# A change to a kernel

A Trainium2 kernel in Tile for eight cores. Each change is traced through the code before it is run; then its result is given, and at the end why.

## The inputs

From the reference program:

~~~python
kernel_name = 'mk_conv_preact_d2_conv_nchw32_4fd965'
def setup_float32(seed: int = 0):
    np.random.seed(seed)
    _w = jnp.asarray
    def _rec_inputs():
        import jax
        import jax.numpy as jnp
        _gk = jax.random.key(0)
        x = -0.00033 + 1 * jax.random.normal(jax.random.fold_in(_gk, 1), (8, 32, 252, 252), jnp.float32)
        return x
    x = _rec_inputs()
    def _L0_conv_setup():
        import jax, jax.numpy as jnp
        import numpy as np
        key = jax.random.key(0)
        k1, k2 = jax.random.split(key)
        x = jax.random.normal(k1, (8, 32, 252, 252), dtype=jnp.float32)
        weight = jax.random.normal(k2, (32, 32, 5, 5), dtype=jnp.float32)
        return {'x': x, 'weight': weight}
    _L0_conv_all = _L0_conv_setup()
    _L0_conv_in = {k: v for k, v in _L0_conv_all.items() if k in ('weight', )}
    del _L0_conv_all
    def _L1_conv_setup():
        import jax, jax.numpy as jnp
        import numpy as np
        key = jax.random.key(0)
        k1, k2 = jax.random.split(key)
        x = jax.random.normal(k1, (8, 32, 252, 252), dtype=jnp.float32)
        weight = jax.random.normal(k2, (32, 32, 5, 5), dtype=jnp.float32)
        return {'x': x, 'weight': weight}
    _L1_conv_all = _L1_conv_setup()
    _L1_conv_in = {k: v for k, v in _L1_conv_all.items() if k in ('weight', )}
    del _L1_conv_all
    return {
        "x": x,
        "L0_conv_weight": _L0_conv_in["weight"],
        "L1_conv_weight": _L1_conv_in["weight"],
    }
def setup_inputs():
    return {k: jnp.asarray(v).astype(jnp.bfloat16) for k, v in setup_float32(0).items()}
~~~

## The kernel

This version passes the check below.

~~~python
import numpy as np
import concourse.bass as bass
import concourse.tile as tile
from concourse import mybir
from concourse.libnrt import (
    PhysicalAddress,
    get_dma_mask_from_physical,
    logical_to_physical_core_id,
)
BF = mybir.dt.bfloat16
F32 = mybir.dt.float32
ALU = mybir.AluOpType
ACTF = mybir.ActivationFunctionType
GROUPS = [list(range(8))]
NIMG, C, H, W = 8, 32, 252, 252
EPS = 1e-5
def input_shard_spec():
    return {}
def _tables():
    selm = np.zeros((8, 128, 2, 4, 16), np.float32)
    for k in range(8):
        own = range(32 * k, min(32 * k + 32, H))
        for layer, off in ((0, -2), (1, -1)):
            for bi, blocks in enumerate(([0], [1, 2, 3, 4, 5, 6], [7], [8])):
                for s in range(4):
                    inside = (32 * k + off + 4 * blocks[0] + s) in own
                    if inside:
                        for c in range(32):
                            selm[k, s * 32 + c, layer, bi, c // 2] = 1.0
    sel2 = np.zeros((128, 16), np.float32)
    for p in range(128):
        sel2[p, (p % 32) // 2] = 1.0 / (2 * H * W)
    eq = np.zeros((2, 2, 128), np.float32)
    eq[0, 0] = 1.0
    eq[1, 1] = 1.0
    ident = np.tile(np.eye(32, dtype=np.float32), (1, 4))
    idm = np.zeros((128, 4, 128), np.float32)
    for o in range(32):
        for r in range(4):
            for s in range(4):
                a = 1.0 if s == r + 1 else 0.0
                b = 1.0 if (s == 0 and r == 3) else 0.0
                for m, v in enumerate((a, (a + b) / 2, (a - b) / 2, b)):
                    idm[s * 32 + o, m, r * 32 + o] = v
    core = np.zeros((8, 128, 2), np.int32)
    core[0, :, 0] = 1
    core[7, :, 1] = 1
    return selm, sel2, eq, ident, idm, core
def kernel(tc, ins, outs):
    nc = tc.nc
    x, w0, w1 = ins["x"], ins["L0_conv_weight"], ins["L1_conv_weight"]
    out = outs[0]
    Pool, SP = mybir.EngineType.Pool, mybir.EngineType.SP
    selm_np, sel2_np, eq_np, ident_np, idm_np, core_np = _tables()
    d_selm = nc.inline_tensor(selm_np.reshape(8, 128, 128))
    d_sel2 = nc.inline_tensor(sel2_np)
    d_eq = nc.inline_tensor(eq_np)
    d_ident = nc.inline_tensor(ident_np)
    d_idm = nc.inline_tensor(idm_np)
    d_core = nc.inline_tensor(core_np)
    from contextlib import ExitStack
    with ExitStack() as es:
        cst = es.enter_context(tc.sbuf_pool(name="cst", bufs=1))
        tp = es.enter_context(tc.sbuf_pool(name="tp", bufs=2))
        vp = es.enter_context(tc.sbuf_pool(name="vp", bufs=2))
        wp = es.enter_context(tc.sbuf_pool(name="wp", bufs=3))
        ep = es.enter_context(tc.sbuf_pool(name="ep", bufs=2))
        op = es.enter_context(tc.sbuf_pool(name="op", bufs=2))
        sp = es.enter_context(tc.sbuf_pool(name="sp", bufs=3))
        rb = es.enter_context(tc.sbuf_pool(name="rb", bufs=2))
        ps = es.enter_context(tc.psum_pool(name="ps", bufs=6))
        ps2 = es.enter_context(tc.psum_pool(name="ps2", bufs=2))
        dr = es.enter_context(tc.tile_pool(name="dr", bufs=3, space=bass.MemoryType.DRAM))
        pid = nc.sync.partition_id()
        e7 = nc.sync.snap(pid // 7)
        e0 = nc.sync.snap((7 - pid) // 7)
        k32 = nc.sync.snap(pid * 32)
        wraw = cst.tile([32, 2, 800], BF, name="wraw")
        nc.scalar.dma_start(out=wraw[:, 0, :], in_=w0[:, :, :, :].rearrange("o i a b -> o (i a b)"))
        ident_f = cst.tile([32, 128], F32, name="ident_f")
        nc.scalar.dma_start(out=ident_f[:], in_=d_ident[:, :])
        selm = cst.tile([128, 2, 4, 16], F32, name="selm")
        nc.sync.dma_start(out=selm[:].rearrange("p a b c -> p (a b c)"), in_=d_selm[bass.ds(pid, 1), :, :].rearrange("o p f -> (o p) f"))
        corem = cst.tile([128, 2], mybir.dt.int32, name="corem")
        nc.sync.dma_start(out=corem[:], in_=d_core[bass.ds(pid, 1), :, :].rearrange("o p f -> (o p) f"))
        nc.scalar.dma_start(out=wraw[:, 1, :], in_=w1[:, :, :, :].rearrange("o i a b -> o (i a b)"))
        idm_f = cst.tile([128, 4, 128], F32, name="idm_f")
        nc.scalar.dma_start(out=idm_f[:], in_=d_idm[:, :, :])
        sel2 = cst.tile([128, 1, 16], F32, name="sel2")
        nc.scalar.dma_start(out=sel2[:, 0, :], in_=d_sel2[:, :])
        eq = cst.tile([2, 2, 128], F32, name="eq")
        nc.scalar.dma_start(out=eq[:], in_=d_eq[:, :, :])
        xt = cst.tile([128, NIMG, 10, 256], BF, name="xt")
        def load_interior(b):
            src = x[b, :, bass.ds(k32 + 2, 24), :].rearrange("c (j q) w -> q c j w", q=4)
            for s in range(4):
                nc.sync.dma_start(out=xt[32 * s : 32 * s + 32, b, 1:7, 1:253], in_=src[s])
        delta0 = {(0, 0): 4, (0, 1): 2}
        delta7 = {(7, 2): -2, (7, 3): -4, (8, 0): -252}
        for s in range(4):
            if s:
                delta7[(8, s)] = -254
            delta7[(9, s)] = -254
        def load_edges(b0, b1):
            for j in (0, 7, 8, 9):
                for s in range(4):
                    row = k32 + (4 * j + s - 2)
                    if (j, s) in delta0:
                        row = row + e0 * delta0[(j, s)]
                    if (j, s) in delta7:
                        row = row + e7 * delta7[(j, s)]
                    row = (row + 504) % 252
                    nc.sync.dma_start(
                        out=xt[32 * s : 32 * s + 32, b0:b1, j, 1:253],
                        in_=x[b0:b1, :, bass.ds(row, 1), :].rearrange("b c o w -> c (b o) w"),
                    )
        load_interior(0)
        load_edges(0, 2)
        load_interior(1)
        load_interior(2)
        load_edges(2, 8)
        for b in range(3, NIMG):
            load_interior(b)
        ident = cst.tile([32, 128], BF, name="ident")
        nc.vector.tensor_copy(ident[:], ident_f[:])
        idm = cst.tile([128, 4, 128], BF, name="idm")
        nc.vector.tensor_copy(idm[:], idm_f[:])
        m16 = cst.tile([128, 2, 252], mybir.dt.uint16, name="m16")
        nc.gpsimd.memset(m16[:], 0)
        for q in range(2):
            nc.vector.tensor_scalar(m16[:, q, :], m16[:, q, :], corem[:, q : q + 1], None, ALU.add)
        wb = cst.tile([128, 2, 4, 640], BF, name="wb")
        nc.gpsimd.memset(wb[:, :, 0, :], 0.0)
        nc.gpsimd.memset(wb[:, :, 3, :], 0.0)
        for l in range(2):
            wv = wraw[:, l, :].rearrange("o (i t) -> o i t", t=25)
            ta = ps.tile([128, 512], F32, name="strm")
            tb = ps.tile([128, 512], F32, name="strm")
            for t in range(25):
                src = wv[:, :, (t % 5) * 5 + t // 5]
                dst = ta[0:32, t * 32 : t * 32 + 32] if t < 15 else tb[0:32, (t - 15) * 32 : (t - 15) * 32 + 32]
                nc.tensor.matmul(dst, lhsT=src, rhs=ident[:, 0:32], start=True, stop=True)
            wt = cst.tile([32, 800], BF, name=f"wt{l}")
            nc.vector.tensor_copy(wt[:, 0:480], ta[0:32, 0:480])
            nc.scalar.copy(wt[:, 480:800], tb[0:32, 0:320])
            tc_ = ps.tile([128, 512], F32, name="strm")
            td = ps.tile([128, 512], F32, name="strm")
            nc.tensor.matmul(tc_[:, 0:480], lhsT=ident[:], rhs=wt[:, 0:480], start=True, stop=True)
            nc.tensor.matmul(td[:, 0:320], lhsT=ident[:], rhs=wt[:, 480:800], start=True, stop=True)
            wl = cst.tile([128, 5, 160], BF, name=f"wl{l}")
            nc.vector.tensor_copy(wl[:, 0:3, :], tc_[:, 0:480].rearrange("p (b f) -> p b f", b=3))
            nc.scalar.copy(wl[:, 3:5, :], td[:, 0:320].rearrange("p (b f) -> p b f", b=2))
            for s in range(4):
                p = slice(32 * s, 32 * s + 32)
                na = (s + 1) * 32
                nb = (4 - s) * 32
                wbA = wb[p, l, 0, :].rearrange("p (b f) -> p b f", b=5)
                wbB = wb[p, l, 3, :].rearrange("p (b f) -> p b f", b=5)
                nc.vector.tensor_copy(wbA[:, :, 0:na], wl[p, :, 160 - na : 160])
                nc.vector.tensor_copy(wbB[:, :, 128 - nb : 128], wl[p, :, 0:nb])
            nc.vector.tensor_tensor(wb[:, l, 1, :], wb[:, l, 0, :], wb[:, l, 3, :], ALU.add)
            nc.vector.tensor_tensor(wb[:, l, 2, :], wb[:, l, 0, :], wb[:, l, 3, :], ALU.subtract)
            nc.vector.tensor_scalar(wb[:, l, 1:3, :], wb[:, l, 1:3, :], 0.5, None, ALU.mult)
        def halo(eng, v):
            eng.tensor_copy(v[:, :, 0:1], v[:, :, 2:3])
            eng.tensor_copy(v[:, :, 253:254], v[:, :, 251:252])
            eng.tensor_copy(v[:, :, 254:255], v[:, :, 250:251])
            eng.tensor_copy(v[:, :, 255:256], v[:, :, 3:4])
        def stats(v, st):
            for bi, (j0, j1) in enumerate(((0, 1), (1, 7), (7, 8), (8, 9))):
                junk = ep.tile([128, 6, 252], BF, name="junk")
                nc.scalar.activation(junk[:, 0 : j1 - j0, :], v[:, j0:j1, 1:253], ACTF.Copy, accum_out=st[:, bi, 0:1])
                junk = ep.tile([128, 6, 252], BF, name="junk")
                nc.scalar.activation(junk[:, 0 : j1 - j0, :], v[:, j0:j1, 1:253], ACTF.Square, accum_out=st[:, bi, 1:2])
        def exchange(sta, la, stb, lb):
            pst = ps2.tile([128, 128], F32, name="pst")
            for q, (st, l) in enumerate(((sta, la), (stb, lb))):
                for bi in range(4):
                    nc.tensor.matmul(pst[0:2, q * 16 : q * 16 + 16], lhsT=st[:, bi, :], rhs=selm[:, l, bi, :], start=(bi == 0), stop=(bi == 3))
            mine = sp.tile([2, 32], F32, name="mine")
            nc.vector.tensor_copy(mine[:], pst[0:2, 0:32])
            every = sp.tile([2, 8, 32], F32, name="every")
            with tc.collective(replica_groups=GROUPS, shared_outs=[every[:]], sems=1, alternate_barrier_sems=True) as cc:
                n = cc.remote_dma_broadcast_einops(every[:], mine[:], remote_sem=cc.sems[0], repeat="R p f -> S p R f")
                cc.wait_inc(cc.sems[0], n, acquire=[every[:]])
            tot = sp.tile([2, 32], F32, name="tot")
            nc.vector.tensor_reduce(tot[:], every[:].rearrange("q r f -> q f r"), mybir.AxisListType.X, ALU.add)
            bc = ps2.tile([128, 128], F32, name="pst")
            for q in range(2):
                nc.tensor.matmul(bc[:, q * 32 : q * 32 + 32], lhsT=eq[:, q, :], rhs=tot[:], start=True, stop=True)
            tmp = sp.tile([128, 4, 16], F32, name="tmp")
            nc.vector.tensor_tensor(tmp[:], bc[:, 0:64].rearrange("p (a g) -> p a g", g=16), sel2[:].broadcast_to([128, 4, 16]), ALU.mult)
            mv = sp.tile([128, 4], F32, name="mv")
            nc.vector.tensor_reduce(mv[:], tmp[:], mybir.AxisListType.X, ALU.add)
            nsq = sp.tile([128, 2], F32, name="nsq")
            nc.vector.scalar_tensor_tensor(nsq[:], mv[:, 0:2], -1.0, mv[:, 0:2], ALU.mult, ALU.mult)
            nc.vector.tensor_tensor(nsq[:], nsq[:], mv[:, 2:4], ALU.add)
            nc.vector.tensor_scalar(nsq[:], nsq[:], 0.0, EPS, ALU.max, ALU.add)
            rs = sp.tile([128, 2], F32, name="rs")
            nc.scalar.activation(nsq[:], nsq[:], ACTF.Sqrt)
            nc.vector.reciprocal(rs[:], nsq[:])
            return [(mv[:, q : q + 1], rs[:, q : q + 1]) for q in range(2)]
        def weights(l, mean, rstd):
            ws = wp.tile([128, 4, 640], BF, name="ws")
            nc.vector.tensor_scalar(ws[:].rearrange("p m f -> p (m f)"), wb[:, l].rearrange("p m f -> p (m f)"), rstd, None, ALU.mult)
            nc.vector.scalar_tensor_tensor(ws[:, :, 384:512], wb[:, l, :, 384:512], rstd, idm[:], ALU.mult, ALU.add)
            hl = sp.tile([128, 2], BF, name="hl")
            nc.vector.tensor_copy(hl[:, 0:1], mean)
            nc.vector.tensor_tensor(hl[:, 1:2], mean, hl[:, 0:1], ALU.subtract)
            bp = ps2.tile([128, 128], F32, name="pst")
            wv = ws[:].rearrange("p m (b f) -> p m b f", b=5)
            for b in range(5):
                nc.tensor.matmul(bp[:, 0:2], lhsT=wv[:, 1, b, :], rhs=hl[:], start=(b == 0), stop=(b == 4))
            bias = sp.tile([128, 3], F32, name="bias")
            hs = sp.tile([128, 1], F32, name="hs")
            nc.vector.tensor_reduce(hs[:], bp[:, 0:2], mybir.AxisListType.X, ALU.add)
            nc.vector.scalar_tensor_tensor(bias[:, 0:1], hs[:], -2.0, mean, ALU.mult, ALU.add)
            nc.vector.tensor_scalar(bias[:, 1:2], bias[:, 0:1], -1.0, None, ALU.mult)
            nc.vector.tensor_scalar(bias[:, 2:3], bias[:, 0:1], 2.0, None, ALU.mult)
            return wv, bias
        def products(wv, t, mats, t0, nt):
            res = {}
            for m in mats:
                strm = ps.tile([128, 512], F32, name="strm")
                for b in range(5):
                    nc.tensor.matmul(
                        strm[:, 0 : nt * 252],
                        lhsT=wv[:, m, b, :],
                        rhs=t[:, m, t0 : t0 + nt, 4 - b : 256 - b],
                        start=(b == 0),
                        stop=(b == 4),
                    )
                res[m] = strm[:, 0 : nt * 252].rearrange("p (t w) -> p t w", t=nt)
            return res
        def evac3(res, bias, nt, dst):
            c2 = ep.tile([128, 2, 252], F32, name="c2")
            e = ep.tile([128, 2, 252], F32, name="e")
            nc.scalar.activation(c2[:, 0:nt], res[2], ACTF.Identity, bias=bias[:, 1:2])
            nc.vector.scalar_tensor_tensor(e[:, 0:nt], c2[:, 0:nt], bias[:, 2:3], res[1], ALU.add, ALU.add)
            nc.vector.tensor_tensor(dst(1), res[1], c2[:, 0:nt], ALU.subtract)
            nc.vector.tensor_tensor(dst(0), res[0], e[:, 0:nt], ALU.add)
            nc.vector.tensor_tensor(dst(2), res[3], e[:, 0:nt], ALU.add)
        def layer0(b, mean, rstd):
            wv, bias = weights(0, mean, rstd)
            v = xt[:, b]
            t = tp.tile([128, 4, 3, 256], BF, name="t")
            va = v[:, 0:9, :].rearrange("p (t i) w -> p i t w", i=3)
            v0, v1, v2 = va[:, 0], va[:, 1], va[:, 2]
            v3 = v[:, 1:10, :].rearrange("p (t i) w -> p i t w", i=3)[:, 2]
            nc.gpsimd.tensor_tensor(t[:, 1], v1, v2, ALU.add)
            nc.gpsimd.tensor_tensor(t[:, 2], v2, v1, ALU.subtract)
            nc.gpsimd.tensor_tensor(t[:, 0], v0, v2, ALU.subtract)
            nc.gpsimd.tensor_tensor(t[:, 3], v3, v1, ALU.subtract)
            y = vp.tile([128, 9, 256], BF, name="y")
            yv = y[:].rearrange("p (t i) w -> p i t w", i=3)
            for t0, nt in ((0, 2), (2, 1)):
                res = products(wv, t, (2, 1, 0, 3), t0, nt)
                evac3(res, bias, nt, lambda i: yv[:, i, t0 : t0 + nt, 1:253])
            nc.vector.copy_predicated(y[0:32, 0, 1:253], m16[64:96, 0, :], y[64:96, 0, 1:253])
            nc.vector.copy_predicated(y[32:64, 7, 1:253], m16[96:128, 1, :], y[96:128, 6, 1:253])
            nc.vector.copy_predicated(y[64:96, 7, 1:253], m16[64:96, 1, :], y[64:96, 6, 1:253])
            nc.vector.copy_predicated(y[96:128, 7, 1:253], m16[32:64, 1, :], y[32:64, 8, 1:253])
            halo(nc.vector, y)
            return y
        def layer1(b, v, mean, rstd):
            wv, bias = weights(1, mean, rstd)
            t = tp.tile([128, 4, 3, 256], BF, name="t")
            va = v[:, 0:6, :].rearrange("p (t i) w -> p i t w", i=3)
            v0, v1, v2 = va[:, 0], va[:, 1], va[:, 2]
            v3 = v[:, 1:7, :].rearrange("p (t i) w -> p i t w", i=3)[:, 2]
            nc.vector.tensor_tensor(t[:, 2, 0:2], v2, v1, ALU.subtract)
            nc.vector.tensor_tensor(t[:, 1, 0:2], v1, v2, ALU.add)
            nc.vector.tensor_tensor(t[:, 0, 0:2], v0, v2, ALU.subtract)
            nc.vector.tensor_tensor(t[:, 3, 0:2], v3, v1, ALU.subtract)
            nc.vector.tensor_tensor(t[:, 1, 2], v[:, 7], v[:, 7], ALU.add)
            nc.vector.tensor_tensor(t[:, 0, 2], v[:, 6], v[:, 7], ALU.subtract)
            nc.vector.tensor_tensor(t[:, 3, 2], v[:, 8], v[:, 7], ALU.subtract)
            o = op.tile([128, 8, 252], BF, name="o")
            ov = o[:, 0:6, :].rearrange("p (t i) w -> p i t w", i=3)
            res = products(wv, t, (2, 1, 0, 3), 0, 2)
            evac3(res, bias, 2, lambda i: ov[:, i])
            res = products(wv, t, (1, 0, 3), 2, 1)
            c1 = ep.tile([128, 2, 252], F32, name="c2")
            nc.scalar.activation(c1[:, 0:1], res[1], ACTF.Identity, bias=bias[:, 0:1])
            nc.vector.tensor_tensor(o[:, 6:7], res[0], c1[:, 0:1], ALU.add)
            nc.vector.tensor_tensor(o[:, 7:8], res[3], c1[:, 0:1], ALU.add)
            return o
        def gather(img, o):
            st = dr.tile([128, 2016], BF, name="st")
            sv = st[:].rearrange("(c q) f -> c (q f)", q=4).rearrange("c (g r w) -> r c g w", r=4, w=252)
            for r in range(4):
                nc.sync.dma_start(out=sv[r], in_=o[r * 32 : r * 32 + 32])
            recv = rb.tile([128, 8, 2016], BF, name="recv")
            with tc.collective(replica_groups=GROUPS, shared_outs=[recv[:]], sems=1, alternate_barrier_sems=True) as cc:
                for arm in tc.SwitchCoreId([Pool, SP], n=128):
                    me = arm.logical % 8
                    base = arm.logical - me
                    def ph(r):
                        return logical_to_physical_core_id(base + r, 0, trn_type="TRN2")
                    if me != 0:
                        t = PhysicalAddress.from_phys(ph(0))
                        mask = get_dma_mask_from_physical(arm.pa.phys, ph(0))
                        cc.remote_dma(recv[:, me, :], st[:], remote_sem=cc.sems[0], pid=t.pnc, routing_id=t.rid, dma_engine_mask=mask)
                    else:
                        cc.wait_entry_barrier(synchronizes=[recv[:]])
                        tot = sum(bin(get_dma_mask_from_physical(ph(s), ph(0))).count("1") for s in range(1, 8))
                        cc.wait_inc(cc.sems[0], tot, acquire=[recv[:]])
                        for r in range(4):
                            nc.sync.dma_start(out=out[img, :, 0:32, :].rearrange("c (g r) w -> r c g w", r=4)[r], in_=o[r * 32 : r * 32 + 32])
                        for k in range(1, 7):
                            nc.sync.dma_start(out=out[img, :, 32 * k : 32 * k + 32, :].rearrange("c (q h) w -> c q (h w)", q=4), in_=recv[:, k, :])
                        last = out[img, :, 224:252, :].rearrange("c h w -> c (h w)")
                        rv = recv[:, 7, :].rearrange("(c q) f -> q c f", q=4)
                        for q in range(4):
                            n = 2016 if q < 3 else 1008
                            nc.sync.dma_start(out=last[:, 2016 * q : 2016 * q + n], in_=rv[q, :, 0:n])
        xst = {}
        def xstats(b):
            halo(nc.gpsimd, xt[:, b])
            xst[b] = sp.tile([128, 4, 2], F32, name="xst")
            stats(xt[:, b], xst[b])
        xstats(0)
        xstats(1)
        gn0, gn1, ys = {}, {}, {}
        gn0[0], gn0[1] = exchange(xst[0], 0, xst[1], 0)
        def do0(b):
            ys[b] = layer0(b, *gn0[b])
            yst = sp.tile([128, 4, 2], F32, name="yst")
            stats(ys[b], yst)
            if b + 2 < NIMG:
                xstats(b + 2)
                gn1[b], gn0[b + 2] = exchange(yst, 1, xst[b + 2], 0)
            else:
                gn1[b], _ = exchange(yst, 1, yst, 1)
        def do1(b):
            gather(b, layer1(b, ys[b], *gn1[b]))
        do0(0)
        do0(1)
        for b in range(NIMG):
            do1(b)
            if b + 2 < NIMG:
                do0(b + 2)
~~~

## The check

Each version is built for the chip and then run in the instruction-level simulator with its race detector on. The run must end, and the outputs must be finite and agree with the reference within bounds. A version can fail by a data race, a semaphore race, a deadlock, NaN or inf, wrong values, a read of memory that it has not written, or a refusal by the build. The simulator fills memory that was never written with NaN and refuses most reads of bytes that still belong to an earlier tile. Tile gives a tile its slot at its first write; tiles of one tag take their slots in the order in which the code first writes them, while other ready work may be reordered; a deadlock over slots is found when the kernel is built.

## Change 1, to the kernel above

~~~diff
--- before.py
+++ after.py
@@ -14,19 +14,19 @@
 GROUPS = [list(range(8))]
 NIMG, C, H, W = 8, 32, 252, 252
 EPS = 1e-5
+TAPS = (0, 1, 2, 4, 3)
 def input_shard_spec():
     return {}
 def _tables():
-    selm = np.zeros((8, 128, 2, 4, 16), np.float32)
+    selm = np.zeros((8, 128, 2, 3, 16), np.float32)
     for k in range(8):
-        own = range(32 * k, min(32 * k + 32, H))
         for layer, off in ((0, -2), (1, -1)):
-            for bi, blocks in enumerate(([0], [1, 2, 3, 4, 5, 6], [7], [8])):
-                for s in range(4):
-                    inside = (32 * k + off + 4 * blocks[0] + s) in own
-                    if inside:
-                        for c in range(32):
-                            selm[k, s * 32 + c, layer, bi, c // 2] = 1.0
+            for s in range(4):
+                for c in range(32):
+                    p = s * 32 + c
+                    selm[k, p, layer, 0, c // 2] = 1.0
+                    selm[k, p, layer, 1, c // 2] = -1.0 if 32 * k + off + s < 0 else 0.0
+                    selm[k, p, layer, 2, c // 2] = 1.0 if 32 * k + off + 28 + s < H else 0.0
     sel2 = np.zeros((128, 16), np.float32)
     for p in range(128):
         sel2[p, (p % 32) // 2] = 1.0 / (2 * H * W)
@@ -52,7 +52,7 @@
     out = outs[0]
     Pool, SP = mybir.EngineType.Pool, mybir.EngineType.SP
     selm_np, sel2_np, eq_np, ident_np, idm_np, core_np = _tables()
-    d_selm = nc.inline_tensor(selm_np.reshape(8, 128, 128))
+    d_selm = nc.inline_tensor(selm_np.reshape(8, 128, 96))
     d_sel2 = nc.inline_tensor(sel2_np)
     d_eq = nc.inline_tensor(eq_np)
     d_ident = nc.inline_tensor(ident_np)
@@ -79,7 +79,7 @@
         nc.scalar.dma_start(out=wraw[:, 0, :], in_=w0[:, :, :, :].rearrange("o i a b -> o (i a b)"))
         ident_f = cst.tile([32, 128], F32, name="ident_f")
         nc.scalar.dma_start(out=ident_f[:], in_=d_ident[:, :])
-        selm = cst.tile([128, 2, 4, 16], F32, name="selm")
+        selm = cst.tile([128, 2, 3, 16], F32, name="selm")
         nc.sync.dma_start(out=selm[:].rearrange("p a b c -> p (a b c)"), in_=d_selm[bass.ds(pid, 1), :, :].rearrange("o p f -> (o p) f"))
         corem = cst.tile([128, 2], mybir.dt.int32, name="corem")
         nc.sync.dma_start(out=corem[:], in_=d_core[bass.ds(pid, 1), :, :].rearrange("o p f -> (o p) f"))
@@ -91,10 +91,10 @@
         eq = cst.tile([2, 2, 128], F32, name="eq")
         nc.scalar.dma_start(out=eq[:], in_=d_eq[:, :, :])
         xt = cst.tile([128, NIMG, 10, 256], BF, name="xt")
-        def load_interior(b):
+        def load_interior(b, eng=None):
             src = x[b, :, bass.ds(k32 + 2, 24), :].rearrange("c (j q) w -> q c j w", q=4)
             for s in range(4):
-                nc.sync.dma_start(out=xt[32 * s : 32 * s + 32, b, 1:7, 1:253], in_=src[s])
+                (eng or nc.sync).dma_start(out=xt[32 * s : 32 * s + 32, b, 1:7, 1:253], in_=src[s])
         delta0 = {(0, 0): 4, (0, 1): 2}
         delta7 = {(7, 2): -2, (7, 3): -4, (8, 0): -252}
         for s in range(4):
@@ -125,7 +125,7 @@
         nc.vector.tensor_copy(ident[:], ident_f[:])
         idm = cst.tile([128, 4, 128], BF, name="idm")
         nc.vector.tensor_copy(idm[:], idm_f[:])
-        m16 = cst.tile([128, 2, 252], mybir.dt.uint16, name="m16")
+        m16 = cst.tile([128, 2, 128], mybir.dt.int32, name="m16")
         nc.gpsimd.memset(m16[:], 0)
         for q in range(2):
             nc.vector.tensor_scalar(m16[:, q, :], m16[:, q, :], corem[:, q : q + 1], None, ALU.add)
@@ -137,7 +137,7 @@
             ta = ps.tile([128, 512], F32, name="strm")
             tb = ps.tile([128, 512], F32, name="strm")
             for t in range(25):
-                src = wv[:, :, (t % 5) * 5 + t // 5]
+                src = wv[:, :, (t % 5) * 5 + TAPS[t // 5]]
                 dst = ta[0:32, t * 32 : t * 32 + 32] if t < 15 else tb[0:32, (t - 15) * 32 : (t - 15) * 32 + 32]
                 nc.tensor.matmul(dst, lhsT=src, rhs=ident[:, 0:32], start=True, stop=True)
             wt = cst.tile([32, 800], BF, name=f"wt{l}")
@@ -167,16 +167,18 @@
             eng.tensor_copy(v[:, :, 254:255], v[:, :, 250:251])
             eng.tensor_copy(v[:, :, 255:256], v[:, :, 3:4])
         def stats(v, st):
-            for bi, (j0, j1) in enumerate(((0, 1), (1, 7), (7, 8), (8, 9))):
-                junk = ep.tile([128, 6, 252], BF, name="junk")
-                nc.scalar.activation(junk[:, 0 : j1 - j0, :], v[:, j0:j1, 1:253], ACTF.Copy, accum_out=st[:, bi, 0:1])
-                junk = ep.tile([128, 6, 252], BF, name="junk")
-                nc.scalar.activation(junk[:, 0 : j1 - j0, :], v[:, j0:j1, 1:253], ACTF.Square, accum_out=st[:, bi, 1:2])
-        def exchange(sta, la, stb, lb):
+            for bi, (j0, j1) in enumerate(((0, 7), (0, 1), (7, 8))):
+                n = j1 - j0
+                junk = ep.tile([128, 7, 252], BF, name="junk")
+                nc.scalar.activation(junk[:, 0:n, :], v[:, j0:j1, 1:253], ACTF.Square, accum_out=st[:, bi, 1:2])
+                junk2 = ep.tile([128, 7, 252], BF, name="junk2")
+                nc.vector.tensor_scalar(junk2[:, 0:n, :], v[:, j0:j1, 1:253], 1.0, 0.0, ALU.mult, ALU.add, accum_out=st[:, bi, 0:1])
+        def exchange(*sts):
             pst = ps2.tile([128, 128], F32, name="pst")
-            for q, (st, l) in enumerate(((sta, la), (stb, lb))):
-                for bi in range(4):
-                    nc.tensor.matmul(pst[0:2, q * 16 : q * 16 + 16], lhsT=st[:, bi, :], rhs=selm[:, l, bi, :], start=(bi == 0), stop=(bi == 3))
+            for q in range(2):
+                st, l = sts[min(q, len(sts) - 1)]
+                for bi in range(3):
+                    nc.tensor.matmul(pst[0:2, q * 16 : q * 16 + 16], lhsT=st[:, bi, :], rhs=selm[:, l, bi, :], start=(bi == 0), stop=(bi == 2))
             mine = sp.tile([2, 32], F32, name="mine")
             nc.vector.tensor_copy(mine[:], pst[0:2, 0:32])
             every = sp.tile([2, 8, 32], F32, name="every")
@@ -202,8 +204,9 @@
             return [(mv[:, q : q + 1], rs[:, q : q + 1]) for q in range(2)]
         def weights(l, mean, rstd):
             ws = wp.tile([128, 4, 640], BF, name="ws")
-            nc.vector.tensor_scalar(ws[:].rearrange("p m f -> p (m f)"), wb[:, l].rearrange("p m f -> p (m f)"), rstd, None, ALU.mult)
-            nc.vector.scalar_tensor_tensor(ws[:, :, 384:512], wb[:, l, :, 384:512], rstd, idm[:], ALU.mult, ALU.add)
+            nc.vector.tensor_scalar(ws[:, :, 512:640], wb[:, l, :, 512:640], rstd, None, ALU.mult)
+            nc.vector.tensor_scalar(ws[:, :, 0:512], wb[:, l, :, 0:512], rstd, None, ALU.mult)
+            nc.gpsimd.tensor_tensor(ws[:, :, 512:640], ws[:, :, 512:640], idm[:], ALU.add)
             hl = sp.tile([128, 2], BF, name="hl")
             nc.vector.tensor_copy(hl[:, 0:1], mean)
             nc.vector.tensor_tensor(hl[:, 1:2], mean, hl[:, 0:1], ALU.subtract)
@@ -226,7 +229,7 @@
                     nc.tensor.matmul(
                         strm[:, 0 : nt * 252],
                         lhsT=wv[:, m, b, :],
-                        rhs=t[:, m, t0 : t0 + nt, 4 - b : 256 - b],
+                        rhs=t[:, m, t0 : t0 + nt, 4 - TAPS[b] : 256 - TAPS[b]],
                         start=(b == 0),
                         stop=(b == 4),
                     )
@@ -256,11 +259,12 @@
             for t0, nt in ((0, 2), (2, 1)):
                 res = products(wv, t, (2, 1, 0, 3), t0, nt)
                 evac3(res, bias, nt, lambda i: yv[:, i, t0 : t0 + nt, 1:253])
-            nc.vector.copy_predicated(y[0:32, 0, 1:253], m16[64:96, 0, :], y[64:96, 0, 1:253])
-            nc.vector.copy_predicated(y[32:64, 7, 1:253], m16[96:128, 1, :], y[96:128, 6, 1:253])
-            nc.vector.copy_predicated(y[64:96, 7, 1:253], m16[64:96, 1, :], y[64:96, 6, 1:253])
-            nc.vector.copy_predicated(y[96:128, 7, 1:253], m16[32:64, 1, :], y[32:64, 8, 1:253])
             halo(nc.vector, y)
+            yi = y[:].rearrange("p a b -> p (a b)").bitcast(mybir.dt.int32).rearrange("p (a b) -> p a b", a=9)
+            nc.vector.copy_predicated(yi[0:32, 0], m16[64:96, 0, :], yi[64:96, 0])
+            nc.vector.copy_predicated(yi[32:64, 7], m16[96:128, 1, :], yi[96:128, 6])
+            nc.vector.copy_predicated(yi[64:96, 7], m16[64:96, 1, :], yi[64:96, 6])
+            nc.vector.copy_predicated(yi[96:128, 7], m16[32:64, 1, :], yi[32:64, 8])
             return y
         def layer1(b, v, mean, rstd):
             wv, bias = weights(1, mean, rstd)
@@ -288,8 +292,6 @@
         def gather(img, o):
             st = dr.tile([128, 2016], BF, name="st")
             sv = st[:].rearrange("(c q) f -> c (q f)", q=4).rearrange("c (g r w) -> r c g w", r=4, w=252)
-            for r in range(4):
-                nc.sync.dma_start(out=sv[r], in_=o[r * 32 : r * 32 + 32])
             recv = rb.tile([128, 8, 2016], BF, name="recv")
             with tc.collective(replica_groups=GROUPS, shared_outs=[recv[:]], sems=1, alternate_barrier_sems=True) as cc:
                 for arm in tc.SwitchCoreId([Pool, SP], n=128):
@@ -298,15 +300,17 @@
                     def ph(r):
                         return logical_to_physical_core_id(base + r, 0, trn_type="TRN2")
                     if me != 0:
+                        for r in range(4):
+                            nc.sync.dma_start(out=sv[r], in_=o[r * 32 : r * 32 + 32])
                         t = PhysicalAddress.from_phys(ph(0))
                         mask = get_dma_mask_from_physical(arm.pa.phys, ph(0))
                         cc.remote_dma(recv[:, me, :], st[:], remote_sem=cc.sems[0], pid=t.pnc, routing_id=t.rid, dma_engine_mask=mask)
                     else:
+                        for r in range(4):
+                            nc.sync.dma_start(out=out[img, :, 0:32, :].rearrange("c (g r) w -> r c g w", r=4)[r], in_=o[r * 32 : r * 32 + 32])
                         cc.wait_entry_barrier(synchronizes=[recv[:]])
                         tot = sum(bin(get_dma_mask_from_physical(ph(s), ph(0))).count("1") for s in range(1, 8))
                         cc.wait_inc(cc.sems[0], tot, acquire=[recv[:]])
-                        for r in range(4):
-                            nc.sync.dma_start(out=out[img, :, 0:32, :].rearrange("c (g r) w -> r c g w", r=4)[r], in_=o[r * 32 : r * 32 + 32])
                         for k in range(1, 7):
                             nc.sync.dma_start(out=out[img, :, 32 * k : 32 * k + 32, :].rearrange("c (q h) w -> c q (h w)", q=4), in_=recv[:, k, :])
                         last = out[img, :, 224:252, :].rearrange("c h w -> c (h w)")
@@ -317,21 +321,24 @@
         xst = {}
         def xstats(b):
             halo(nc.gpsimd, xt[:, b])
-            xst[b] = sp.tile([128, 4, 2], F32, name="xst")
+            xst[b] = sp.tile([128, 3, 2], F32, name="xst")
             stats(xt[:, b], xst[b])
+        gn0, gn1, ys = {}, {}, {}
         xstats(0)
+        (gn0[0],) = exchange((xst[0], 0))[:1]
         xstats(1)
-        gn0, gn1, ys = {}, {}, {}
-        gn0[0], gn0[1] = exchange(xst[0], 0, xst[1], 0)
+        (gn0[1],) = exchange((xst[1], 0))[:1]
         def do0(b):
+            more = b + 2 < NIMG
+            if more:
+                xstats(b + 2)
             ys[b] = layer0(b, *gn0[b])
-            yst = sp.tile([128, 4, 2], F32, name="yst")
+            yst = sp.tile([128, 3, 2], F32, name="yst")
             stats(ys[b], yst)
-            if b + 2 < NIMG:
-                xstats(b + 2)
-                gn1[b], gn0[b + 2] = exchange(yst, 1, xst[b + 2], 0)
-            else:
-                gn1[b], _ = exchange(yst, 1, yst, 1)
+            got = exchange((yst, 1), *([(xst[b + 2], 0)] if more else []))
+            gn1[b] = got[0]
+            if more:
+                gn0[b + 2] = got[1]
         def do1(b):
             gather(b, layer1(b, ys[b], *gn1[b]))
         do0(0)
~~~

### Trace

1. The diff in order.
 - `TAPS = (0, 1, 2, 4, 3)`: new column-tap order.
 - `selm` goes from four to three blocks, with weights 1, -1/0 and 1/0; `d_selm` becomes [8,128,96].
 - `load_interior` gains `eng=None`.
 - `m16` becomes int32 [128,2,128].
 - The transposes take tap `TAPS[t // 5]`.
 - `stats` has three ranges; ScalarE squares, VectorE sums through `accum_out`; new tag `junk2`.
 - `exchange` takes one or two pairs.
 - `weights` adds `idm` at 512:640 on GpSimd.
 - `products` indexes with `TAPS[b]`.
 - `layer0` runs `halo` first, then int32 predicated copies.
 - `gather` moves the writes of `st` into the arms with `me != 0`, and core 0's `out` rows before the barrier wait.
 - The first exchange is split; `xstats(b + 2)` precedes `layer0(b)`.

2. Does the tap order agree at all three places? Block t//5 of `wt`, `wl` and `wb` now holds column `TAPS[t//5]`. `products` reads `4 - TAPS[b] : 256 - TAPS[b]`. For b=0 that is 4:256; for b=2, 2:254; for b=3 the tap is 4 and the window 0:252; for b=4 the tap is 3 and the window 1:253. The residual stood at block 3, columns 384:512, window 1:253; it now stands at 512:640, block 4, same window. The five bias matmuls sum all blocks, so order does not matter there. The places agree.

3. Does the three-block mask count each row once? Block range 0:7 with weight 1 covers local rows 32k+off to 32k+off+27, and block 7 adds four more.
 - Layer 0, off=-2: k=0 gives -2..29, and the -1 weights on block 0 for s=0,1 leave 0..29. k=1 gives 30..61. k=7 gives 222..249, plus 250 and 251 because 250+s < 252 for s=0,1.
 - Layer 1, off=-1: k=0 gives 0..30, k=1 gives 31..62, k=7 gives 223..250 plus 251.
 Both are exact partitions of 0..251. The borrowed rows are true data: `xt` block 0 of core 1 loads rows 30..33, and `y` row 32k-1 already serves layer 1. The substituted `y` row on core 0 is added and subtracted again, leaving only fp32 rounding.

4. Are all bytes of `st` [128,3,2] written before the matmuls? bi=0,1,2 write column 1 from ScalarE and column 0 from VectorE, and the three matmuls read `st[:, bi, :]`. `start` is at 0 and `stop` at 2. The q=1 group starts after q=0 has finished, so the has_written clear over the bank harms nothing; the Trainium skill's PSUM page says only bits are cleared, not data. The `tensor_scalar` takes multiply by 1.0, add 0.0; its accumulator with ALU.add is a sum, in fp32 `st`. VectorE has an accumulator output form of this instruction.

5. Does `exchange` with one pair leave holes? `sts[min(q, len(sts) - 1)]` repeats the only pair, so columns 0:32 of `pst` are filled. At b=6 and 7, `got[0]` is used alone. The first two calls take `[:1]` and unpack one. Legal.

6. Do the extra exchanges break slot lifetimes in `sp` (bufs=3)? `mv` and `rs` go: Ea slot 0, Eb slot 1, do0(0) slot 2, do0(1) slot 0 again. Ea's `gn0[0]` is last read in `layer0(0)`, written earlier in the code. do0(2) takes slot 1, whose `gn0[1]` was read by `layer0(1)`. do0(3) takes slot 2: `gn1[0]` was read in do1(0), `gn0[2]` in do0(2). At the end, do0(7) takes the slot of do0(4), whose `gn1[4]` was read by do1(4) and `gn0[6]` by do0(6). No reader follows its successor's first write. `xst` of image 3 reuses image 0's slot, read by Ea. `y` keeps its two-slot order.

7. Space in bytes per partition: `cst` 67168, `tp` 12288, `vp` 9216, `wp` 15360, `ep` (3528+3528+2016+2016)*2 = 22176, `op` 8064, `sp` about 5376, `rb` 64512. The sum is about 204160 against about 212,800 usable, leaving some 8.6 KB. It fits.

8. Are the int32 predicated copies right? `y` has 2304 bf16 per partition, 1152 words, nine rows of 128; `m16[.., 128]` matches. Evacuation writes columns 1:253 of all nine rows, and `halo` then writes 0 and 253..255, so all words are written. Copying a whole row carries its already correct halo, equal to recomputing it. Sources keep their order: row 7 targets read rows 6 and 8, never row 7. The mask and source partitions match (64:96 with 64:96, 96:128 with 96:128, 32:64 with 32:64), one quadrant each. Could int32 pass through fp32 and lose bits? The VectorE page describes reinterpreting bf16 as INT32 for a copy as the same bytes; for the predicated form the Trainium skill does not say. It remains a risk. The mask itself is 0+0 or 0+1, exact.

9. `weights`: both `tensor_scalar` writes cover 0:640, then GpSimd adds `idm` [128,4,128] in place, all in SBUF. GpSimd never touches PSUM here. The tile's tracked accesses order VectorE, GpSimd and then the matmuls. Double bf16 rounding of the diagonal is small beside the bf16 output.

10. `gather`: does `remote_dma` read `st` before it lands? In an arm with `me != 0`, four SP DMAs write `sv[r]`, jointly all of `st`; the remote DMA then reads `st[:]`, a tracked read-after-write within the arm. Core 0 never reads `st`. Core 0's early DMAs read `o` and write rows 0:32 of `out`, disjoint from the later rows 32:252, and need no barrier. The arm already held SP DMAs from `o`, so such accesses are traced there. First write of `st` inside an arm: each image's `st` is written and read within its own switch, so no cycle shows.

11. Could Pool stall in a circle, now that `weights` needs it? The arm for image b needs `o` from `layer1(b)`, whose Pool add precedes it; later adds wait on earlier exchanges through `rstd`, in the same order on all cores. No cycle appears.

12. Weighing: no certain fault was found. The riskiest new access is the read of `st` by `remote_dma` after in-arm writes, closed by the four `sv[r]` DMAs in the same arm; the int32 predicated copy comes next. The forecast is a pass.

Verdict before the run: it passes the check (chance of passing: 71 in 100).

### Result

The version passed the check.

## Why change 1 passed

A near version read memory that it had not written, or went out of bounds:

~~~text
concourse.bass_interp.WorkerFailure: Worker process crashed during simulation: 1 (exit code 1), 2 (exit code 1), 3 (exit code 1), 4 (exit code 1), 5 (exit code 1), 6 (exit code 1), 7 (exit code 1), 8 (exit code 1)
Worker 1 raised RuntimeError: Attempt to read data for sbuf tensor y_458 (id: 62) accessed memory that's partially uninitialized
(The other workers' errors are in this exception's `raised`, and on stderr.)
~~~

From that version to this one:

~~~diff
--- before.py
+++ after.py
@@ -260,4 +260,5 @@
                 res = products(wv, t, (2, 1, 0, 3), t0, nt)
                 evac3(res, bias, nt, lambda i: yv[:, i, t0 : t0 + nt, 1:253])
+            halo(nc.vector, y)
             yi = y[:].rearrange("p a b -> p (a b)").bitcast(mybir.dt.int32).rearrange("p (a b) -> p a b", a=9)
             nc.vector.copy_predicated(yi[0:32, 0], m16[64:96, 0, :], yi[64:96, 0])
@@ -265,5 +266,4 @@
             nc.vector.copy_predicated(yi[64:96, 7], m16[64:96, 1, :], yi[64:96, 6])
             nc.vector.copy_predicated(yi[96:128, 7], m16[32:64, 1, :], yi[32:64, 8])
-            halo(nc.vector, y)
             return y
         def layer1(b, v, mean, rstd):
~~~

The place most likely to break was the predicated copy in `layer0`. It used to touch only columns 1:253, as bf16. It now works on `yi`, an int32 view whose rows span all 256 bf16 columns, for example `yi[64:96, 0]` into `yi[0:32, 0]`. `evac3` writes only `yv[:, i, t0 : t0 + nt, 1:253]`, so columns 0 and 253 to 255 of `y` are still unwritten after it. The line that keeps this right is `halo(nc.vector, y)`, placed before the copies: it writes exactly columns 0, 253, 254 and 255 of every row, from columns 2, 251, 250 and 3, all already evacuated.

The near version had the same int32 copies but ran `halo` after them. Its message, a read of tensor `y_458` that is "partially uninitialized", fits this: the first such copy reads words holding columns 0 and 253 to 255 before anything wrote them. The message does not name the instruction, but the place of `halo` is all that differs, and no other read of `y` ahead of that line reaches those columns. The deciding rule, that a read of unwritten bytes is refused, comes from the check and the message. With the halo first, the copied rows carry their own correct halo, since it is a per-row function of the interior.

The trace in hindsight. The forecast was right. Step 8 decided it: evacuation fills 1:253, "`halo` then writes 0 and 253..255, so all words are written", and the copied halo equals a recomputed one. Step 12 ranked the `st` read above these copies, though the near version failed at the copies.

Step 7's "`cst` 67168" holds with each tile padded to 32 bytes per partition: the tiles add to 67144, and `corem` grows from 8 to 32. Its `ep` figure leaves that padding out: `junk` and `junk2` take 3552 each, not 3528, so `ep` is 22272 and the sum 204256. It still fits.

Step 8's doubt about int32 losing bits is answered by the pass only for the simulator and within the check's bounds; on a chip, not run.

To carry over. When a copy is widened from a sub-range to whole rows by a bitcast view, check that every byte of the wider row is written earlier in the code, including edge columns that a later helper used to fill.
